# A change to a kernel

A Trainium2 kernel in Tile for eight cores. Each change is traced through the code before it is run; then its result is given, and at the end why.

## The inputs

From the reference program:

~~~python
kernel_name = 'mk_seq_preln_d1_jaxref_r8_70b0e6'
~~~

The reference program's inputs, by name, type and shape, before any split over the cores:

~~~text
L0_attn_x: bfloat16 [1, 1024, 256]
L0_attn_Wq: bfloat16 [256, 256]
L0_attn_bq: bfloat16 [256]
L0_attn_Wk: bfloat16 [256, 256]
L0_attn_bk: bfloat16 [256]
L0_attn_Wv: bfloat16 [256, 256]
L0_attn_bv: bfloat16 [256]
L0_attn_Wo: bfloat16 [256, 256]
L0_attn_bo: bfloat16 [256]
L0_ffn_gate_w: bfloat16 [256, 768]
L0_ffn_up_w: bfloat16 [256, 768]
L0_ffn_down_w: bfloat16 [768, 256]
L0_ffn_gate_scale: bfloat16 [768]
L0_ffn_up_scale: bfloat16 [768]
L0_ffn_down_scale: bfloat16 [256]
~~~

## The kernel

This version passes the check below.

~~~python
import numpy as np
import ml_dtypes
from contextlib import ExitStack
import concourse.bass as bass
from concourse import mybir
BF = mybir.dt.bfloat16
F32 = mybir.dt.float32
I16 = mybir.dt.int16
ALU = mybir.AluOpType
ACTF = mybir.ActivationFunctionType
NORM2_MAX = 240.0 ** 2
G8 = [list(range(8))]
ALL8 = ("core_a", "core_b", "hbm")
NH, E, FI = 16, 256, 768
def input_shard_spec():
    return {"L0_attn_x": (None, ALL8, None)}
def _const_tables():
    hm = np.zeros((128, 8, 128), np.float32)
    for p in range(128):
        hm[p, p // 16] = 1.0
    d = np.arange(128) % 16
    theta = np.power(10000.0, -(d // 2 * 2).astype(np.float64) / 16.0).astype(np.float32)
    sign = np.where(d % 2 == 0, -1.0, 1.0)
    slot = np.arange(128)
    per = []
    for r in range(8):
        mask = (slot[:, None] <= 8 * np.arange(16)[None, :] + r).astype(np.float64)
        ang = ((128 * r + slot)[None, :].astype(np.float32) * theta[:, None]).astype(np.float64)
        per.append(np.concatenate([np.cos(ang), np.sin(ang) * sign[:, None], mask], axis=1))
    b = lambda a: a.astype(ml_dtypes.bfloat16)
    cen = (np.eye(256) - 1.0 / 256).reshape(2, 128, 256).transpose(1, 0, 2).reshape(128, 512)
    shm = np.where(np.arange(1031)[None, :] - 7 <= 8 * slot[:, None], 0.0, -1e30)
    return b(shm), b(np.concatenate([hm.reshape(128, 1024), cen], axis=1)), b(np.concatenate(per, axis=0))
def kernel(tc, ins, outs):
    nc = tc.nc
    out = outs[0]
    shm_np, hm_np, tab_np = _const_tables()
    shm_d = nc.inline_tensor(shm_np, name="shifted_mask")
    hm_d = nc.inline_tensor(hm_np, name="head_tab")
    tab_d = nc.inline_tensor(tab_np, name="core_tab")
    V, S, P, G, SP = nc.vector, nc.scalar, nc.tensor, nc.gpsimd, nc.sync
    with ExitStack() as st:
        sb = st.enter_context(tc.sbuf_pool(name="sb", bufs=1))
        ps = st.enter_context(tc.psum_pool(name="ps", bufs=1))
        T = lambda shape, dt, name: sb.tile(shape, dt, name=name)
        B = lambda bank, shape, dt, name, off=0: ps.tile(shape, dt, name=name, offset=2048 * bank + off)
        st.enter_context(tc.manual_schedule())
        x_sb = T([128, E], BF, "x_sb"); xq_sb = T([128, E], BF, "xq_sb")
        tab = T([128, 272], BF, "tab"); ident = T([128, 128], BF, "ident"); hmc = T([128, 1536], BF, "hmc")
        hmx = hmc[:, 0:1024].rearrange("p (h q) -> p h q", h=8)
        cen = hmc[:, 1024:1536].rearrange("p (t e) -> p t e", t=2)
        wk = T([128, 2, E], BF, "wk"); wq = T([128, 2, E], BF, "wq")
        wv = T([128, 2, E], BF, "wv"); wo = T([128, 2, E], BF, "wo")
        brow = T([128, 3, E], BF, "brow"); brs = T([128, 2, E], BF, "brs"); borow = T([1, E], BF, "borow"); dsrow = T([1, E], BF, "dsrow"); gsrow = T([1, 2, 128], BF, "gsrow")
        fw = T([128, 768], BF, "fw")
        wt = lambda n: ins[n][:, :].rearrange("(t p) e -> p t e", p=128)
        row = lambda n: ins[n][:].rearrange("(o f) -> o f", o=1)
        V.memset(brow[:], 0.0)
        SP.dma_start(out=x_sb[:], in_=ins["L0_attn_x"][0])
        S.dma_start(out=wq[:], in_=wt("L0_attn_Wq"))
        S.dma_start(out=wk[:], in_=wt("L0_attn_Wk"))
        for i, b in enumerate(("bq", "bk", "bv")):
            G.dma_start(out=brow[0:1, i, :], in_=row("L0_attn_" + b))
        pid = SP.partition_id()
        S.dma_start(out=wv[:], in_=wt("L0_attn_Wv"))
        SP.dma_start(out=tab[:], in_=tab_d[bass.ds(pid * 128, 128), :])
        SP.dma_start(out=hmc[:], in_=hm_d[:, :])
        ti = SP.snap(pid * 3 // 4)
        SP.dma_start(out=fw[:, 0:256].rearrange("p (k c) -> p k c", k=2), in_=wt("L0_ffn_gate_w").rearrange("p k (t c) -> t p k c", t=6)[bass.ds(ti, 1)].rearrange("o p k c -> (o p) k c"))
        SP.dma_start(out=fw[:, 256:512].rearrange("p (k c) -> p k c", k=2), in_=wt("L0_ffn_up_w").rearrange("p k (t c) -> t p k c", t=6)[bass.ds(ti, 1)].rearrange("o p k c -> (o p) k c"))
        SP.dma_start(out=fw[:, 512:768], in_=ins["L0_ffn_down_w"][bass.ds(ti * 128, 128), :])
        SP.dma_start(out=wo[:], in_=wt("L0_attn_Wo"))
        SP.dma_start(out=gsrow[:, 0, :], in_=row("L0_ffn_gate_scale")[:, bass.ds(ti * 128, 128)])
        SP.dma_start(out=gsrow[:, 1, :], in_=row("L0_ffn_up_scale")[:, bass.ds(ti * 128, 128)])
        SP.dma_start(out=dsrow[:], in_=row("L0_ffn_down_scale"))
        SP.dma_start(out=borow[:], in_=row("L0_attn_bo"))
        mask = tab[:, 256:272]
        negm = T([128, 1024], BF, "negm")
        SP.dma_start(out=negm[:], in_=shm_d[:, bass.ds(7 - pid, 1024)])
        dz = T([128, 512], BF, "dz"); V.memset(dz[:], 0.0)
        mhalf = T([128, 1], F32, "mhalf"); V.memset(mhalf[:], -0.5)
        dum = T([128, 1], F32, "dum")
        S.activation(dum[:], mhalf[:], ACTF.Exp)
        onef = T([128, 128], BF, "onef"); V.memset(onef[:], 1.0)
        ones = onef[0:1, :]
        G.affine_select(out=ident[:], in_=onef[:], compare_op=ALU.is_equal, fill=0.0, base=0, pattern=[[-1, 128]], channel_multiplier=1)
        vp = T([128, NH, 17], BF, "vp")
        V.memset(vp[:, :, 16:17], 1.0)
        Pt = [T([128, 8, 128], BF, "P%d" % R) for R in range(8)]
        V.memset(Pt[4][:, :, 0:64], 0.0)
        V.memset(brs[:], 0.0)
        for R in (1, 2):
            V.memset(Pt[R][:, :, 0:16 * R], 0.0)
        dmy = B(7, [128, 512], F32, "dmy")
        def spin(n, w=512, d=None):
            for _ in range(n):
                P.matmul((d or dmy)[:, 0:w], lhsT=dz[:, 0:128], rhs=dz[:, 0:w], start=True, stop=True)
        def ln_stats(src, nm):
            stt = T([128, 6], F32, nm + "s"); mv = T([128, 2], F32, nm + "mv")
            ve = T([128, 1], F32, nm + "ve"); rs = T([128, 1], F32, nm + "rs")
            V.bn_stats(stt[:], src)
            V.bn_aggr(mv[:], stt[:])
            V.tensor_scalar(ve[:], mv[:, 1:2], 1e-5, None, ALU.add)
            G.tensor_tensor(rs[:], ve[:], mhalf[:], ALU.pow)
            return mv, rs
        def ln_apply(dst, src, st_):
            V.tensor_scalar(dst, src, st_[0][:, 0:1], st_[1][:], ALU.subtract, ALU.mult)
        swp = lambda ap: ap.rearrange("p (i s) -> p i s", s=2)[:, :, ::-1]
        def w_transpose(p, w, t):
            for k in range(2):
                P.transpose(p[:, k, :], w[:, t, k * 128:(k + 1) * 128], ident[:])
        def bias_mm(p, bi, half):
            for s in range(2):
                P.matmul(p[:, s, :], lhsT=(brs if s else brow)[:, bi, half * 128:half * 128 + 128], rhs=onef[:], start=(s == 0), stop=False, skip_group_check=True)
        def proj(p, wT, half):
            for s in range(2):
                for k in range(2):
                    P.matmul(p[:, s, :], lhsT=wT[half][s][:, k, :], rhs=xnT[:, k, :], start=False, stop=(k == 1), skip_group_check=True)
        kg = [T([128, 8, 128], BF, "kg%d" % i) for i in range(2)]
        qg = [T([128, 128], BF, "qg%d" % i) for i in range(2)]
        vg = T([128, 8, NH * 17], BF, "vg")
        wgl = T([128, 8, 768], BF, "wgl")
        ng = T([128, 8, 32], BF, "ng")
        ccm = tc.collective(replica_groups=G8, shared_outs=[xq_sb[:], kg[0][:], qg[0][:], qg[1][:], kg[1][:], vg[:], ng[:], wgl[:]], sems=8)
        cc = ccm.__enter__()
        sems = cc.sems
        waits = []
        def bcast(dst, src, **kw):
            i = len(waits)
            waits.append((sems[i], cc.remote_dma_broadcast_einops(dst, src, remote_sem=sems[i], **kw), dst))
        def acquire(*ids):
            for i in ids:
                cc.wait_inc(waits[i][0], waits[i][1], acquire=[waits[i][2]])
        wTs = {n: [[T([128, 2, 128], BF, "%sT%d%d" % (n, t, s)) for s in range(2)] for t in range(2)] for n in ("wq", "wk")}
        def evac_half(n, t, p):
            S.copy(wTs[n][t][0][:], p[:])
            S.copy(wTs[n][t][1][:].rearrange("p k (i s) -> p k i s", s=2), p[:].rearrange("p k (i s) -> p k i s", s=2)[:, :, :, ::-1])
        spin(5)
        stk = ln_stats(x_sb[:], "lnk")
        xn = T([128, E], BF, "xn"); xnT = T([128, 2, 128], BF, "xnT")
        ln_apply(xn[:], x_sb[:], stk)
        V.tensor_copy(brs[0:1].rearrange("p k (i s) -> p (k i) s", s=2), swp(brow[0:1, 0:2, :].rearrange("p k f -> p (k f)")))
        pwT = [B(i, [128, 2, 128], BF, "pw%d" % i) for i in range(4)]
        wl = (("wq", 0, wq), ("wk", 0, wk), ("wq", 1, wq), ("wk", 1, wk))
        def w_prep(i):
            n, t, w = wl[i]
            w_transpose(pwT[i], w, t)
            evac_half(n, t, pwT[i])
        w_prep(0)
        spin(1, 256)
        w_prep(1)
        w_prep(2)
        pq = [B(4, [128, 2, 128], F32, "pq0"), B(0, [128, 2, 128], F32, "pq1")]
        pk = [B(5, [128, 2, 128], F32, "pk0"), B(1, [128, 2, 128], F32, "pk1")]
        xp = B(6, [128, 2, 128], BF, "xp")
        for k in range(2):
            P.transpose(xp[:, k, :], xn[:, k * 128:(k + 1) * 128], ident[:])
        V.tensor_copy(xnT[:], xp[:])
        bcast(xq_sb[:], x_sb[:], rearrange="R (c S) f -> S (R c) f", sizes={"c": 16, "S": 8})
        for R in (3, 5):
            V.memset(Pt[R][:, :, 0:16 * R], 0.0)
        for R in (7, 6):
            G.memset(Pt[R][:, :, 0:16 * R], 0.0)
        w_prep(3)
        bias_mm(pq[0], 0, 0)
        bias_mm(pk[0], 1, 0)
        kT = [T([128, 128], BF, "kT%d" % i) for i in range(2)]
        qs = [T([128, 8, 16], BF, "qs%d" % i) for i in range(2)]
        t_ = {}
        def rmul(p, nm):
            t_[nm] = T([128, 2, 128], BF, "r" + nm)
            V.tensor_tensor(t_[nm][:], p[:], tab[:, 0:256].rearrange("p (s q) -> p s q", s=2), ALU.mult)
        def radd(dst, nm):
            r = (lambda ap: ap.rearrange("p (c s) -> p c s", s=8)) if nm[0] == "q" else (lambda ap: ap)
            V.tensor_tensor(dst, r(t_[nm][:, 0, :]), r(t_[nm][:, 1, :]), ALU.add)
        A2A = dict(rearrange="R p (S c) -> S p (R c)", sizes={"S": 8, "c": 16})
        qbd = [[T([128, 4, 128], BF, "qbd%d%d" % (i, g)) for g in range(2)] for i in range(2)]
        def expand(half):
            for hg in range(2):
                V.tensor_tensor(qbd[half][hg][:], qg[half][:].unsqueeze(1).broadcast_to([128, 4, 128]), hmx[:, 4 * hg:4 * hg + 4, :], ALU.mult)
        proj(pq[0], wTs["wq"], 0)
        rmul(pq[0], "q0")
        proj(pk[0], wTs["wk"], 0)
        rmul(pk[0], "k0")
        radd(qs[0][:].rearrange("p s c -> p c s"), "q0")
        radd(kT[0][:], "k0")
        bcast(qg[0][:], qs[0][:].rearrange("p s c -> p (s c)"), **A2A)
        bcast(kg[0][:], kT[0][:], repeat="R p f -> S p R f")
        wvT = T([128, 2, E], BF, "wvT"); woT = T([128, 2, E], BF, "woT"); woc = T([128, 2, E], BF, "woc")
        pwv = B(6, [128, 2, 2, 128], BF, "pwv")
        for t in range(2):
            w_transpose(pwv[:, t], wv, t)
        S.copy(wvT[:].rearrange("p k (t f) -> p t k f", t=2), pwv[:])
        bias_mm(pq[1], 0, 1)
        bias_mm(pk[1], 1, 1)
        proj(pq[1], wTs["wq"], 1)
        rmul(pq[1], "q1")
        proj(pk[1], wTs["wk"], 1)
        rmul(pk[1], "k1")
        pv = B(3, [128, E], F32, "pv")
        P.matmul(pv[:], lhsT=onef[:], rhs=brow[:, 2, :], start=True, stop=False)
        for k in range(2):
            P.matmul(pv[:], lhsT=xnT[:, k, :], rhs=wvT[:, k, :], start=False, stop=(k == 1))
        S.copy(vp[:, :, 0:16], pv[:].rearrange("p (h d) -> p h d", d=16))
        bcast(vg[:], vp[:].rearrange("p h d -> p (h d)"), repeat="R p f -> S p R f")
        acquire(1, 2)
        expand(0)
        radd(qs[1][:].rearrange("p s c -> p c s"), "q1")
        radd(kT[1][:], "k1")
        bcast(qg[1][:], qs[1][:].rearrange("p s c -> p (s c)"), **A2A)
        bcast(kg[1][:], kT[1][:], repeat="R p f -> S p R f")
        nrm = T([128, 32], BF, "nrm"); sq = [T([128, 128], BF, "sq%d" % i) for i in range(4)]
        for i, v in enumerate((kT[0][:], kT[1][:], qs[0][:].rearrange("p s c -> p (s c)"), qs[1][:].rearrange("p s c -> p (s c)"))):
            G.tensor_tensor(sq[i][:], v, v, ALU.mult)
        pwo = B(0, [128, 2, 2, 128], BF, "pwo"); pwc = B(1, [128, 2, E], F32, "pwc")
        for t in range(2):
            w_transpose(pwo[:, t], wo, t)
        for k in range(2):
            for t in range(2):
                P.matmul(pwc[:, k, :], lhsT=wo[:, t, k * 128:(k + 1) * 128], rhs=cen[:, t, :], start=(t == 0), stop=(t == 1))
        S.copy(woT[:].rearrange("p k (t f) -> p t k f", t=2), pwo[:])
        S.copy(woc[:], pwc[:])
        pgs = B(5, [128, 385], F32, "pgs")
        scl = T([128, 384], BF, "scl"); usb = T([128, 1], F32, "usb")
        P.matmul(pgs[:, 0:128], lhsT=ones, rhs=gsrow[:, 0, :], start=True, stop=True)
        P.matmul(pgs[:, 128:384], lhsT=ones, rhs=dsrow[:], start=True, stop=True)
        P.matmul(pgs[:, 384:385], lhsT=gsrow[:, 1, :], rhs=ones[:, 0:1], start=True, stop=True)
        V.tensor_copy(scl[:], pgs[:, 0:384])
        V.tensor_copy(usb[:], pgs[:, 384:385])
        acquire(0)
        px = B(7, [128, E], F32, "px")
        sx = T([128, 6], F32, "sx"); mx = T([128, 2], F32, "mx"); xbc = T([128, E], BF, "xbc")
        def x_bo(p):
            P.matmul(p, lhsT=ones, rhs=borow[:], start=True, stop=False)
            P.matmul(p, lhsT=ident[:], rhs=xq_sb[:], start=False, stop=True)
        x_bo(px[:])
        po = [B(6, [128, 8, 17], F32, "po0"), None]
        def po_zero(half):
            P.matmul(po[half][:].rearrange("p h d -> p (h d)"), lhsT=dz[:, 0:128], rhs=dz[:, 0:136], start=True, stop=True)
        fe = T([128, 768], BF, "fe"); fq = T([128, 768], BF, "fq")
        f2 = lambda t: t[:, 0:256].rearrange("p (k c) -> p k c", k=2)
        round_ops = [
            lambda: V.tensor_scalar(fe[:].bitcast(I16), fw[:].bitcast(I16), 0x7F80, None, ALU.bitwise_and),
            lambda: V.tensor_scalar(fe[:], fe[:], 2.0 ** -6, 24.0, ALU.max, ALU.mult),
            lambda: V.tensor_tensor(fw[:], fw[:], fe[:], ALU.add),
            lambda: (G.tensor_tensor(fw[:, 0:256], fw[:, 0:256], fe[:, 0:256], ALU.subtract),
                     G.tensor_tensor(fw[:, 512:768], fw[:, 512:768], fe[:, 512:768], ALU.subtract),
                     G.tensor_tensor(fq[:, 256:512], fw[:, 256:512], fe[:, 256:512], ALU.subtract)),
            lambda: V.tensor_tensor(f2(fq), f2(fw), scl[:, 0:128].unsqueeze(1).broadcast_to([128, 2, 128]), ALU.mult),
            lambda: V.scalar_tensor_tensor(fq[:, 512:768], fw[:, 512:768], usb[:], scl[:, 128:384], ALU.mult, ALU.mult),
        ]
        chunks = [(0, c) for c in ((4,), (0,), (1, 7), (2, 6), (3, 5))] + [(1, c) for c in ((0,), (1, 7), (2, 6), (3, 5), (4,))]
        SLB = (4, 2, 0)
        sviews = {}
        def smm(c):
            half, Rs = chunks[c]
            one = Rs == (4,)
            Sp = B(SLB[c % 3], [128, 2, 256 if one else 512], F32, "S%d" % c)
            off = 0
            views = []
            for R in Rs:
                w = 128 - 16 * R
                for hg in range(2):
                    P.matmul(Sp[:, hg, off:off + 4 * w].rearrange("p (h q) -> p h q", h=4), lhsT=kg[half][:, R, :],
                             rhs=qbd[half][hg][:, :, 16 * R:], start=True, stop=True)
                views.append((R, Sp[:, :, off:off + 4 * w].rearrange("p g (h q) -> p g h q", h=4)))
                off += 4 * w
            sviews[c] = views
        def exps(c):
            for R, v in sviews[c]:
                S.activation(Pt[R][:, :, 16 * R:].rearrange("p (g h) q -> p g h q", g=2), v, ACTF.Exp, scale=0.25)
        def masks(c):
            for R, v in sviews[c]:
                dg = Pt[R][:, :, 16 * R:16 * R + 16]
                V.tensor_tensor(dg, dg, mask.unsqueeze(1).broadcast_to([128, 8, 16]), ALU.mult)
        def scores(c):
            smm(c); exps(c); masks(c)
        def pvs(c):
            half, Rs = chunks[c]
            for R in Rs:
                for h in range(8):
                    P.matmul(po[half][:, h, :], lhsT=Pt[R][:, h, :], rhs=vg[:, R, (half * 8 + h) * 17:(half * 8 + h + 1) * 17],
                             start=False, stop=True, skip_group_check=True)
        oT = T([128, 2, 128], BF, "oT")
        def safe_attention():
            sm = T([128, 1024], F32, "sm"); pb = T([128, 1024], BF, "pb"); pbT = T([128, 8, 128], BF, "pbT")
            rm = T([128, 1], F32, "rm"); nb = T([128, 1], F32, "nb")
            for half in range(2):
                pof = B(3, [128, 8, 17], F32, "pof%d" % half)
                P.matmul(pof[:].rearrange("p h d -> p (h d)"), lhsT=dz[:, 0:128], rhs=dz[:, 0:136], start=True, stop=True)
                for h in range(8):
                    Sf = B(0, [128, 1024], F32, "Sf%d%d" % (half, h))
                    for b in range(2):
                        P.matmul(Sf[:, 512 * b:512 * b + 512], lhsT=qbd[half][h // 4][:, h % 4, :],
                                 rhs=kg[half][:, 4 * b:4 * b + 4, :].rearrange("p r k -> p (r k)"), start=True, stop=True)
                    for b in range(2):
                        V.tensor_tensor(sm[:, 512 * b:512 * b + 512], Sf[:, 512 * b:512 * b + 512], negm[:, 512 * b:512 * b + 512], ALU.add)
                    V.tensor_reduce(rm[:], sm[:], mybir.AxisListType.X, ALU.max)
                    V.tensor_scalar(nb[:], rm[:], -0.25, None, ALU.mult)
                    S.activation(pb[:], sm[:], ACTF.Exp, bias=nb[:], scale=0.25)
                    ptf = B(2, [128, 8, 128], BF, "ptf%d%d" % (half, h))
                    for R in range(8):
                        P.transpose(ptf[:, R, :], pb[:, 128 * R:128 * R + 128], ident[:])
                    V.tensor_copy(pbT[:], ptf[:])
                    for R in range(8):
                        P.matmul(pof[:, h, :], lhsT=pbT[:, R, :], rhs=vg[:, R, (half * 8 + h) * 17:(half * 8 + h + 1) * 17],
                                 start=False, stop=True, skip_group_check=True)
                rd = T([128, 8], F32, "rdf%d" % half); on = T([128, 8, 16], BF, "onf%d" % half)
                V.reciprocal(rd[:], pof[:, :, 16])
                V.tensor_tensor(on[:], pof[:, :, 0:16], rd[:].unsqueeze(2).broadcast_to([128, 8, 16]), ALU.mult)
                opf = B(4, [128, 128], BF, "opf%d" % half)
                P.transpose(opf[:], on[:].rearrange("p h d -> p (h d)"), ident[:])
                V.tensor_copy(oT[:, half, :], opf[:])
            x_bo(pw)
            x1c(xbc, ident[:], first=True)
            for half in range(2):
                P.matmul(pw, lhsT=oT[:, half, :], rhs=woT[:, half, :], start=False, stop=True, skip_group_check=True)
                x1c(woc[:, half], oT[:, half, :], last=half == 1)
        def normalise(half):
            rd = T([128, 8], F32, "rd%d" % half); on = T([128, 8, 16], BF, "on%d" % half)
            V.reciprocal(rd[:], po[half][:, :, 16])
            V.tensor_tensor(on[:], po[half][:, :, 0:16], rd[:].unsqueeze(2).broadcast_to([128, 8, 16]), ALU.mult)
            return on
        def o_transpose(half, on):
            P.transpose(op[half], on[:].rearrange("p h d -> p (h d)"), ident[:])
            V.tensor_copy(oT[:, half, :], op[half])
        scores(0)
        V.bn_stats(sx[:], px[:])
        V.bn_aggr(mx[:], sx[:])
        V.tensor_scalar(xbc[:], px[:], mx[:, 0:1], None, ALU.subtract)
        scores(1)
        po_zero(0)
        pn = B(7, [128, 32], F32, "pn")
        for i in range(4):
            P.matmul(pn[:, 8 * i:8 * i + 8], lhsT=sq[i][:], rhs=hmx[:, :, 0], start=True, stop=True)
        V.tensor_copy(nrm[:], pn[:])
        bcast(ng[:], nrm[:], repeat="R p f -> S p R f")
        round_ops[0](); round_ops[1]()
        scores(2)
        acquire(4)
        expand(1)
        acquire(3)
        scores(3)
        pvs(0)
        round_ops[2]()
        acquire(5)
        scores(4)
        pvs(1)
        round_ops[3]()
        scores(5)
        pvs(2)
        for f in round_ops[4:]:
            f()
        po[1] = B(7, [128, 8, 17], F32, "po1")
        po_zero(1)
        bcast(wgl[:], fq[:], repeat="R p f -> S p R f")
        scores(6)
        pvs(3)
        acquire(6)
        nm = T([128, 32], BF, "nm"); nmx = T([16, 2], F32, "nmx"); okf = T([16, 1], BF, "okf"); thr = T([16, 1], F32, "thr")
        flag = T([1, 1], mybir.dt.int32, "flag")
        V.memset(thr[:], NORM2_MAX)
        V.tensor_reduce(nm[:], ng[:].rearrange("p r c -> p c r"), mybir.AxisListType.X, ALU.max)
        ptn = B(2, [16, 2, 128], BF, "ptn")
        for i in range(2):
            P.transpose(ptn[:, i, :], nm[:, 16 * i:16 * i + 16], ident[:])
        V.tensor_reduce(nmx[:], ptn[:], mybir.AxisListType.X, ALU.max)
        V.scalar_tensor_tensor(okf[:], nmx[:, 0:1], nmx[:, 1:2], thr[:], ALU.mult, ALU.is_le)
        pfl = B(2, [1, 1], F32, "pfl")
        P.matmul(pfl[:], lhsT=okf[:], rhs=onef[0:16, 0:1], start=True, stop=True)
        V.tensor_copy(flag[:], pfl[:])
        acquire(7)
        ccm.__exit__(None, None, None)
        yg = T([128, 8, E], BF, "yg")
        cc2 = st.enter_context(tc.collective(replica_groups=G8, shared_outs=[yg[32 * a:32 * a + 32] for a in range(4)], sems=4))
        smm(7)
        exps(7)
        pvs(4)
        on0 = normalise(0)
        masks(7)
        smm(8)
        exps(8)
        t6 = B(6, [128, 512], F32, "t6")
        op = [t6[:, 256:320].bitcast(BF), None]
        pw = t6[:, 0:256]
        pvs(5)
        o_transpose(0, on0)
        masks(8)
        scores(9)
        pc = B(5, [128, 2, 128], F32, "pc")
        pvs(6)
        x_bo(pw)
        def x1c(lhs, rhs, first=False, last=False):
            for k in range(2):
                P.matmul(pc[:, k, :], lhsT=lhs[:, k * 128:k * 128 + 128], rhs=rhs, start=first and k == 0, stop=last, skip_group_check=True)
        x1c(xbc, ident[:], first=True)
        pvs(7)
        P.matmul(pw, lhsT=oT[:, 0, :], rhs=woT[:, 0, :], start=False, stop=True, skip_group_check=True)
        x1c(woc[:, 0], oT[:, 0, :])
        pvs(8)
        S.activation(dum[:], Pt[4][:, 0, 127:128], ACTF.Silu)
        pvs(9)
        fl = nc.values_load(flag[:], engines=[mybir.EngineType.PE, mybir.EngineType.Activation, mybir.EngineType.DVE], min_val=0, max_val=16)
        dmy = B(1, [128, 512], F32, "dmy1")
        op[1] = B(4, [128, 128], BF, "op1")[:]
        spin(2, 512, dmy)
        on1 = normalise(1)
        o_transpose(1, on1)
        spin(1, 512, dmy)
        P.matmul(pw, lhsT=oT[:, 1, :], rhs=woT[:, 1, :], start=False, stop=True, skip_group_check=True)
        x1c(woc[:, 1], oT[:, 1, :], last=True)
        with tc.If(fl < 16, preferred_fallthrough_block=False):
            safe_attention()
        spin(1, 512, B(1, [128, 512], F32, "dmy2"))
        hT = T([128, 2, 128], BF, "hT")
        S.copy(hT[:], pc[:])
        rs2 = ln_stats(pw, "ln2")[1]
        wsl = (wgl[:, 0:3:2], wgl[:, 3:5], wgl[:, 6:7], wgl[:, 7:8])
        fbank, tbank = (2, 3, 0, 1), (4, 5, 7, 2)
        pgu = []
        for g, w in enumerate(wsl):
            n = w.shape[1]
            pgu.append(B(fbank[g], [128, 2, n, 128], F32, "pgu%d" % g))
            for u in range(2):
                for k in range(2):
                    P.matmul(pgu[g][:, u], lhsT=hT[:, k, :], rhs=w[:, :, u * 256 + k * 128:u * 256 + (k + 1) * 128], start=(k == 0), stop=(k == 1))
        sgs, pfs = [], []
        for g, w in enumerate(wsl):
            n = w.shape[1]
            sg = T([128, n, 128], F32, "sg%d" % g); f = T([128, n, 128], BF, "f%d" % g)
            S.activation(sg[:], pgu[g][:, 0], ACTF.Silu, scale=rs2[:])
            V.scalar_tensor_tensor(f[:], pgu[g][:, 1], rs2[:], sg[:], ALU.mult, ALU.mult)
            sgs.append(f)
        def f_transpose(g):
            n = wsl[g].shape[1]
            pf = B(tbank[g], [128, n, 128], BF, "pf%d" % g); fT = T([128, n, 128], BF, "fT%d" % g)
            for t in range(n):
                P.transpose(pf[:, t, :], sgs[g][:, t, :], ident[:])
            (S.copy if g < 3 else V.tensor_copy)(fT[:], pf[:])
            pfs.append(fT)
        def down(g):
            for t in range(wsl[g].shape[1]):
                P.matmul(pw, lhsT=pfs[g][:, t, :], rhs=wsl[g][:, t, 512:768], start=False, stop=True, skip_group_check=True)
        f_transpose(0)
        f_transpose(1)
        f_transpose(2)
        down(0)
        f_transpose(3)
        down(1)
        down(2)
        down(3)
        ys = [T([128, E], BF, "y%d" % a) for a in range(4)]
        i2 = []
        for a in range(4):
            rows = slice(32 * a, 32 * a + 32)
            (S.copy if a % 2 else V.tensor_copy)(ys[a][rows], pw[rows])
            i2.append(cc2.remote_dma_broadcast_einops(yg[rows], ys[a][rows, :], remote_sem=cc2.sems[a], repeat="R p f -> S p R f"))
        for a in range(4):
            rows = slice(32 * a, 32 * a + 32)
            cc2.wait_inc(cc2.sems[a], i2[a], acquire=[yg[rows]])
            SP.dma_start(out=out[0, 256 * a:256 * a + 256, :].rearrange("(j r) e -> j (r e)", r=8), in_=yg[rows].rearrange("p r e -> p (r e)"))
~~~

## The check

Each version is built for the chip and then run in the instruction-level simulator with its race detector on. The run must end, and the outputs must be finite and agree with the reference within bounds. A version can fail by a data race, a semaphore race, a deadlock, NaN or inf, wrong values, a read of memory that it has not written, or a refusal by the build. The simulator fills memory that was never written with NaN and refuses most reads of bytes that still belong to an earlier tile. Tile gives a tile its slot at its first write; tiles of one tag take their slots in the order in which the code first writes them, while other ready work may be reordered; a deadlock over slots is found when the kernel is built.

## Change 1, to the kernel above

~~~diff
--- before.py
+++ after.py
@@ -76,7 +76,6 @@
         SP.dma_start(out=borow[:], in_=row("L0_attn_bo"))
         mask = tab[:, 256:272]
         negm = T([128, 1024], BF, "negm")
-        SP.dma_start(out=negm[:], in_=shm_d[:, bass.ds(7 - pid, 1024)])
         dz = T([128, 512], BF, "dz"); V.memset(dz[:], 0.0)
         mhalf = T([128, 1], F32, "mhalf"); V.memset(mhalf[:], -0.5)
         dum = T([128, 1], F32, "dum")
@@ -330,11 +329,6 @@
         V.tensor_scalar(xbc[:], px[:], mx[:, 0:1], None, ALU.subtract)
         scores(1)
         po_zero(0)
-        pn = B(7, [128, 32], F32, "pn")
-        for i in range(4):
-            P.matmul(pn[:, 8 * i:8 * i + 8], lhsT=sq[i][:], rhs=hmx[:, :, 0], start=True, stop=True)
-        V.tensor_copy(nrm[:], pn[:])
-        bcast(ng[:], nrm[:], repeat="R p f -> S p R f")
         round_ops[0](); round_ops[1]()
         scores(2)
         acquire(4)
@@ -342,6 +336,13 @@
         acquire(3)
         scores(3)
         pvs(0)
+        pn = B(7, [128, 32], F32, "pn")
+        for i in range(4):
+            P.matmul(pn[:, 8 * i:8 * i + 8], lhsT=sq[i][:], rhs=hmx[:, :, 0], start=True, stop=True)
+        V.tensor_copy(nrm[:], pn[:])
+        bcast(ng[:], nrm[:], repeat="R p f -> S p R f")
+        V.memset(negm[0:1, 0:1], 0.0)
+        SP.dma_start(out=negm[:], in_=shm_d[:, bass.ds(7 - pid, 1024)])
         round_ops[2]()
         acquire(5)
         scores(4)
@@ -351,35 +352,35 @@
         pvs(2)
         for f in round_ops[4:]:
             f()
-        po[1] = B(7, [128, 8, 17], F32, "po1")
-        po_zero(1)
         bcast(wgl[:], fq[:], repeat="R p f -> S p R f")
         scores(6)
         pvs(3)
         acquire(6)
+        acquire(7)
+        ccm.__exit__(None, None, None)
+        yg = T([128, 8, E], BF, "yg")
         nm = T([128, 32], BF, "nm"); nmx = T([16, 2], F32, "nmx"); okf = T([16, 1], BF, "okf"); thr = T([16, 1], F32, "thr")
         flag = T([1, 1], mybir.dt.int32, "flag")
         V.memset(thr[:], NORM2_MAX)
         V.tensor_reduce(nm[:], ng[:].rearrange("p r c -> p c r"), mybir.AxisListType.X, ALU.max)
-        ptn = B(2, [16, 2, 128], BF, "ptn")
-        for i in range(2):
-            P.transpose(ptn[:, i, :], nm[:, 16 * i:16 * i + 16], ident[:])
-        V.tensor_reduce(nmx[:], ptn[:], mybir.AxisListType.X, ALU.max)
-        V.scalar_tensor_tensor(okf[:], nmx[:, 0:1], nmx[:, 1:2], thr[:], ALU.mult, ALU.is_le)
-        pfl = B(2, [1, 1], F32, "pfl")
-        P.matmul(pfl[:], lhsT=okf[:], rhs=onef[0:16, 0:1], start=True, stop=True)
-        V.tensor_copy(flag[:], pfl[:])
-        acquire(7)
-        ccm.__exit__(None, None, None)
-        yg = T([128, 8, E], BF, "yg")
         cc2 = st.enter_context(tc.collective(replica_groups=G8, shared_outs=[yg[32 * a:32 * a + 32] for a in range(4)], sems=4))
         smm(7)
         exps(7)
         pvs(4)
         on0 = normalise(0)
+        ptn = B(7, [16, 2, 128], BF, "ptn")
+        for i in range(2):
+            P.transpose(ptn[:, i, :], nm[:, 16 * i:16 * i + 16], ident[:])
+        V.tensor_reduce(nmx[:], ptn[:], mybir.AxisListType.X, ALU.max)
+        V.scalar_tensor_tensor(okf[:], nmx[:, 0:1], nmx[:, 1:2], thr[:], ALU.mult, ALU.is_le)
         masks(7)
         smm(8)
         exps(8)
+        pfl = B(7, [1, 1], F32, "pfl")
+        P.matmul(pfl[:], lhsT=okf[:], rhs=onef[0:16, 0:1], start=True, stop=True)
+        V.tensor_copy(flag[:], pfl[:])
+        po[1] = B(7, [128, 8, 17], F32, "po1")
+        po_zero(1)
         t6 = B(6, [128, 512], F32, "t6")
         op = [t6[:, 256:320].bitcast(BF), None]
         pw = t6[:, 0:256]
@@ -398,9 +399,8 @@
         P.matmul(pw, lhsT=oT[:, 0, :], rhs=woT[:, 0, :], start=False, stop=True, skip_group_check=True)
         x1c(woc[:, 0], oT[:, 0, :])
         pvs(8)
-        S.activation(dum[:], Pt[4][:, 0, 127:128], ACTF.Silu)
         pvs(9)
-        fl = nc.values_load(flag[:], engines=[mybir.EngineType.PE, mybir.EngineType.Activation, mybir.EngineType.DVE], min_val=0, max_val=16)
+        fl = nc.values_load(flag[:], engines=[mybir.EngineType.PE, mybir.EngineType.Activation, mybir.EngineType.DVE, mybir.EngineType.Pool], min_val=0, max_val=16)
         dmy = B(1, [128, 512], F32, "dmy1")
         op[1] = B(4, [128, 128], BF, "op1")[:]
         spin(2, 512, dmy)
@@ -409,51 +409,58 @@
         spin(1, 512, dmy)
         P.matmul(pw, lhsT=oT[:, 1, :], rhs=woT[:, 1, :], start=False, stop=True, skip_group_check=True)
         x1c(woc[:, 1], oT[:, 1, :], last=True)
-        with tc.If(fl < 16, preferred_fallthrough_block=False):
+        ys = [T([128, E], BF, "y%d" % a) for a in range(4)]
+        def ffn(x):
+            S.activation(dum[:], mhalf[:], ACTF.Silu)
+            spin(1, 512, B(1, [128, 512], F32, "dmy2" + x))
+            hT = T([128, 2, 128], BF, "hT" + x)
+            S.copy(hT[:], pc[:])
+            rs2 = ln_stats(pw, "ln2" + x)[1]
+            wsl = (wgl[:, 0:3:2], wgl[:, 3:5], wgl[:, 6:7], wgl[:, 7:8])
+            fbank, tbank = (2, 3, 0, 1), (4, 7, 2, 3)
+            pgu = []
+            for g, w in enumerate(wsl):
+                n = w.shape[1]
+                pgu.append(B(fbank[g], [128, 2, n, 128], F32, "pgu%d" % g + x))
+                for u in range(2):
+                    for k in range(2):
+                        P.matmul(pgu[g][:, u], lhsT=hT[:, k, :], rhs=w[:, :, u * 256 + k * 128:u * 256 + (k + 1) * 128], start=(k == 0), stop=(k == 1))
+            sgs, pfs = [], []
+            for g, w in enumerate(wsl):
+                n = w.shape[1]
+                sg = T([128, n, 128], F32, "sg%d" % g + x); f = T([128, n, 128], BF, "f%d" % g + x)
+                S.activation(sg[:], pgu[g][:, 0], ACTF.Silu, scale=rs2[:])
+                V.scalar_tensor_tensor(f[:], pgu[g][:, 1], rs2[:], sg[:], ALU.mult, ALU.mult)
+                sgs.append(f)
+            def f_transpose(g):
+                n = wsl[g].shape[1]
+                pf = B(tbank[g], [128, n, 128], BF, "pf%d" % g + x); fT = T([128, n, 128], BF, "fT%d" % g + x)
+                for t in range(n):
+                    P.transpose(pf[:, t, :], sgs[g][:, t, :], ident[:])
+                (S.copy if g < 3 else V.tensor_copy)(fT[:], pf[:])
+                pfs.append(fT)
+            def down(g):
+                for t in range(wsl[g].shape[1]):
+                    P.matmul(pw, lhsT=pfs[g][:, t, :], rhs=wsl[g][:, t, 512:768], start=False, stop=True, skip_group_check=True)
+            f_transpose(0)
+            f_transpose(1)
+            f_transpose(2)
+            down(0)
+            f_transpose(3)
+            down(1)
+            down(2)
+            down(3)
+            for a in range(4):
+                rows = slice(32 * a, 32 * a + 32)
+                (S.copy if a % 2 else V.tensor_copy)(ys[a][rows], pw[rows])
+        with tc.If(fl < 16, preferred_fallthrough_block=False) as cmp:
             safe_attention()
-        spin(1, 512, B(1, [128, 512], F32, "dmy2"))
-        hT = T([128, 2, 128], BF, "hT")
-        S.copy(hT[:], pc[:])
-        rs2 = ln_stats(pw, "ln2")[1]
-        wsl = (wgl[:, 0:3:2], wgl[:, 3:5], wgl[:, 6:7], wgl[:, 7:8])
-        fbank, tbank = (2, 3, 0, 1), (4, 5, 7, 2)
-        pgu = []
-        for g, w in enumerate(wsl):
-            n = w.shape[1]
-            pgu.append(B(fbank[g], [128, 2, n, 128], F32, "pgu%d" % g))
-            for u in range(2):
-                for k in range(2):
-                    P.matmul(pgu[g][:, u], lhsT=hT[:, k, :], rhs=w[:, :, u * 256 + k * 128:u * 256 + (k + 1) * 128], start=(k == 0), stop=(k == 1))
-        sgs, pfs = [], []
-        for g, w in enumerate(wsl):
-            n = w.shape[1]
-            sg = T([128, n, 128], F32, "sg%d" % g); f = T([128, n, 128], BF, "f%d" % g)
-            S.activation(sg[:], pgu[g][:, 0], ACTF.Silu, scale=rs2[:])
-            V.scalar_tensor_tensor(f[:], pgu[g][:, 1], rs2[:], sg[:], ALU.mult, ALU.mult)
-            sgs.append(f)
-        def f_transpose(g):
-            n = wsl[g].shape[1]
-            pf = B(tbank[g], [128, n, 128], BF, "pf%d" % g); fT = T([128, n, 128], BF, "fT%d" % g)
-            for t in range(n):
-                P.transpose(pf[:, t, :], sgs[g][:, t, :], ident[:])
-            (S.copy if g < 3 else V.tensor_copy)(fT[:], pf[:])
-            pfs.append(fT)
-        def down(g):
-            for t in range(wsl[g].shape[1]):
-                P.matmul(pw, lhsT=pfs[g][:, t, :], rhs=wsl[g][:, t, 512:768], start=False, stop=True, skip_group_check=True)
-        f_transpose(0)
-        f_transpose(1)
-        f_transpose(2)
-        down(0)
-        f_transpose(3)
-        down(1)
-        down(2)
-        down(3)
-        ys = [T([128, E], BF, "y%d" % a) for a in range(4)]
+            ffn("s")
+        with cmp.Else():
+            ffn("f")
         i2 = []
         for a in range(4):
             rows = slice(32 * a, 32 * a + 32)
-            (S.copy if a % 2 else V.tensor_copy)(ys[a][rows], pw[rows])
             i2.append(cc2.remote_dma_broadcast_einops(yg[rows], ys[a][rows, :], remote_sem=cc2.sems[a], repeat="R p f -> S p R f"))
         for a in range(4):
             rows = slice(32 * a, 32 * a + 32)
~~~

### Trace

1. Hunks in order.
- Hunk 1 drops the early SP load of `negm`.
- Hunk 2 removes `pn` (bank 7) and the `ng` broadcast from before `scores(2)`.
- Hunk 3 puts them after `pvs(0)`, then adds `V.memset(negm[0:1, 0:1], 0.0)` and the `negm` load.
- Hunk 4 moves `po[1]` (bank 7), `acquire(7)`, the exit of `ccm` and the norm test. `ptn` and `pfl` go from bank 2 to bank 7.
- Hunk 5 drops the early Silu and adds Pool to `values_load`.
- Hunk 6 wraps the tail in `ffn(x)`, traced in both the If and the Else. `tbank` goes from (4,5,7,2) to (4,7,2,3), and the `ys` copies move inside the branches.

2. Are the broadcast indices still right? `bcast` numbers itself by `len(waits)`. The order is xq 0, qg0 1, kg0 2, vg 3, qg1 4, kg1 5, ng 6, wgl 7. The `ng` call still stands before the `wgl` call, so 6 and 7 keep their meaning and eight semaphores suffice. `acquire(6)` and `acquire(7)` both come after both calls.

3. Could the later `ng` broadcast make the cores wait in a ring? Before sending it, a core has passed `acquire(4)` and `acquire(3)`. Broadcasts 3 and 4 are issued on every core before `acquire(0)`, and none depends on 6. The wait for 6 comes after `pvs(3)`, after every core's own send. No cycle arises.

4. What does `negm` hold? The memset writes one element, then the load writes all [128, 1024], with columns 7 - pid to 1030 - pid of a 1031-wide table: 7..1030 for pid 0 and 0..1023 for pid 7. Both are in bounds. The two writes overlap at element (0,0), so the dependency tracker orders the DMA after the memset. The sole reader is `V.tensor_tensor(sm..., negm..., ALU.add)` in `safe_attention`, after the load in program order. The whole tile is written before that read. The memset runs on VectorE with nothing behind it that it waits for, so SP cannot be held for ever.

5. Bank 7 in the new order is `dmy`, `px`, `pn`, `ptn`, `pfl`, `po1`, `pf1`.
- `px` is last read by `V.tensor_scalar(xbc[:], px[:], ...)`, before `scores(1)`; `pn` is written after `pvs(0)`.
- `pn` is last read by the copy to `nrm`; `ptn` is written much later, after `pvs(4)`.
- `ptn` is last read by the reduce into `nmx`; `pfl` needs `okf`, which needs `nmx`.
- `pfl` is last read by the copy to `flag`; then `po_zero(1)` writes.

Each of these four handovers goes from a VectorE read to a TensorE write, ordered by the tile release. Sizes are small: `ptn` is 512 bytes and `po1` is 8*17*4 = 544, each in one bank.

6. Is `po[1]` needed before it exists? It is `None` until after `exps(8)`. `pvs(c)` uses `po[half]`; chunks 0 to 4 have half 0 and chunks 5 to 9 have half 1. `pvs(4)` uses `po[0]`. `pvs(5)` is the first half 1 use and follows `po_zero(1)`. The `start=True` matmul covers 136 columns on all partitions, so the has_written bits are set on those columns and `pvs(5)` accumulates onto zeros. Nothing else writes bank 7 until `pf1`.

7. Do PE and DVE wait on each other around the flag? PE order is smm(7), pvs(4), two `ptn` transposes, smm(8), `pfl`, po_zero(1), pvs(5). DVE order is normalise(0), nmx, okf, masks(7), flag copy, then the transpose evacuation. normalise(0) needs pvs(4). nmx needs the transposes. masks(7) needs exps(7), which needs smm(7). The flag copy needs `pfl`, which needs okf. smm(8) takes banks 0 and 1, last read by exps(5). Every edge points backward in both lists.

8. Does work between `ccm.__exit__` and the second collective harm anything? `V.tensor_reduce(nm..., ng...)` now follows the exit, but `ng` was acquired by `acquire(6)`, and `wgl` was likewise read after the exit. `yg` is not written before the second collective is entered, and `nm`, `thr` are local.

9. Engines of the branches: `ffn` uses S, P, V and, through `ln_stats`, `G.tensor_tensor(rs[:], ve[:], mhalf[:], ALU.pow)`. All four stand in the extended `engines=[...]`. Its operands `ve` and `mhalf` are SBUF, so GpSimd touches no PSUM. No SP or DMA instruction is inside the branches; the broadcasts and output DMAs are after the Else. The flag is in SBUF and written before the load.

10. Banks in `ffn`. `pgu0..3` take banks 2, 3, 0, 1 and `dmy2` takes bank 1.
- g=0: bank 4 previously held `op1`, read in `o_transpose(1, on1)` before the If, or `opf` in the safe path.
- g=1: bank 7 held `po1`, whose last readers are in `normalise(1)` before the If.
- g=2: bank 2 held `pgu0`, read by the Silu and the `scalar_tensor_tensor` for g=0.
- g=3: bank 3 held `pgu1`, read for g=1.

Can pf2 wait on something queued behind it? All four Silu and f instructions are traced before any `f_transpose`, and the four `pgu` groups are done on PE before that. PE's wait is on earlier VectorE work. Bank 5 (`pc`) is left alone in both branches, so a tile from outside is not displaced inside one of them.

11. Names: `"pgu%d" % g + x` formats first, then appends, so the If and Else tiles differ. `x1c`, `pw`, `pc` are bound before either branch is traced. `dum` reads `mhalf`, written near the start. In the If, `safe_attention` restarts `pw` and `pc` with start=True on the first matmul and finishes them before `ffn("s")`; in the Else both are complete from `x1c(woc[:, 1], ..., last=True)`.

12. Is `ys` written on both paths? Each `ys[a]` gets rows 32a to 32a+31 in either copy of `ffn`, and the broadcasts read only those rows. Its first write sits inside the If, with another in the Else; the tile object is made outside and read after both. Whether the builder minds that a slot is taken inside a branch is not stated by the Trainium skill; the printed lines give no overlap, as `ys` has its own name and slot. The S and V copies of `pw` act on different quadrants of bank 6, which the Trainium skill's PSUM page says may be accessed together.

13. Space: the second `ffn` copy adds 512 (hT) + 3072 (sg) + 1536 (f) + 1536 (fT) and a few stats bytes, under 7 KiB. The large tiles (`Pt` 16 KiB, `wgl` 12 KiB, others 4 KiB or less) leave the sum far below about 208 KiB.

14. Weighing: no step ended in a fault. The riskiest new access is the first write of `ys` and the fixed-bank tiles in two exclusive branches; it is closed by `with cmp.Else():` directly following the If, with both calls writing every row read later. The next is bank 7, closed by `V.tensor_copy(flag[:], pfl[:])` before `po_zero(1)`. The remaining doubt is the builder's handling of allocations in the branches. The forecast is that the version passes.

Verdict before the run: it passes the check (chance of passing: 80 in 100).

### Result

The version passed the check.

## Why change 1 passed

A near version deadlocked:

~~~text
concourse.bass_interp.DeadlockException: Deadlock detected!
Tile pf1s_1139 (needed by I-1141, InstMatmult from kernel.py::439) is waiting for a slot of tag 'offset=10240 bytes=2048 bufs=1 align_bytes=32' of pool 'ps' (bufs=1); all of that tag's slots are held by pc_540.
If the tiles on a line above must be live at the same time, raise bufs= for their tag or give some of them another tag.
If tiles on the same bytes must be live at the same time, give one of them other bytes, for example with offset= or a larger ring window.
Core 0, ins I-1142, InstMatmult from kernel.py::439 deadlocked waiting for instruction I-1141, InstMatmult from kernel.py::439 to start in instruction I-1142
[cut]
~~~

From that version to this one:

~~~diff
--- before.py
+++ after.py
@@ -418,5 +418,5 @@
             rs2 = ln_stats(pw, "ln2" + x)[1]
             wsl = (wgl[:, 0:3:2], wgl[:, 3:5], wgl[:, 6:7], wgl[:, 7:8])
-            fbank, tbank = (2, 3, 0, 1), (4, 5, 7, 2)
+            fbank, tbank = (2, 3, 0, 1), (4, 7, 2, 3)
             pgu = []
             for g, w in enumerate(wsl):
~~~

The place most likely to break is the bank of the transposes in `ffn`, because this code is now traced inside the If arm and the Else arm. `pc` is a tile in bank 5, written before the branch, and both copies of `ffn` read it in `S.copy(hT[:], pc[:])`. A tile's slot is freed only after all its accessors, and a tile written before an If and used inside it keeps its bytes until the If ends, so `pc` stays live through both arms.

The near version had `(4, 5, 7, 2)`, which puts `pf1s` on bank 5 inside the If arm. The message says so: `pf1s_1139` waits for the slot at `offset=10240` (2048 × 5), held by `pc_540`. `pc` was written before the If and is used inside it, so it keeps its bytes until the If ends, which a tile inside the If arm cannot wait for; the message names the holder, not that rule. The build stopped there, so no program existed.

This version's `(4, 7, 2, 3)` leaves bank 5 alone. Bank 4's outside tile `op1` and bank 7's `po1` have their last readers before the If, and banks 2 and 3 held `pgu0` and `pgu1` of the same arm. In the starting kernel bank 5 was safe because the tail was straight code outside any branch, with `pc` read once, by `S.copy(hT[:], pc[:])`, before `pf1` was written.

The deciding rule comes from the message together with the code's accessors.

On a chip. No chip run of this version is shown, and a pass in the simulator leaves that open.

The trace in hindsight. Step 10 decided it: "Bank 5 (`pc`) is left alone in both branches". It did not spell out that `pc`, written before the If and used inside it, stays live through both arms, but its check of banks 4, 7, 2 and 3 holds.

Step 3 is false in "a core has passed `acquire(4)` and `acquire(3)`": `acquire` executes nothing and holds no engine. The later reads of `qg[1]` and `vg` wait for the counts; the absence of a ring stands.

Step 13 is false in "others 4 KiB or less": `vg` is 8 × 272 × 2 = 4352 bytes. The conclusion is unaffected.

Step 12 left the builder's handling of `ys` slots in the arms open; the pass settles that for the build and simulator.

To carry over. When a tail is duplicated into If and Else arms with fixed PSUM offsets, list every tile written before the branch that either arm or later code uses, and check that no tile inside either arm takes its bank.
